# A change to a kernel

A Trainium2 kernel in Tile for eight cores. Each change is traced through the code before it is run; then its result is given, and at the end why.

## The inputs

From the reference program:

~~~python
kernel_name = 'mk_conv_preact_d4_conv_nhwc16_8ad157'
~~~

The reference program's inputs, by name, type and shape, before any split over the cores:

~~~text
x: bfloat16 [4, 32, 32, 16]
L0_conv_M: bfloat16 [32, 32, 1, 32, 32, 1]
L0_conv_W: bfloat16 [32, 32, 1, 32, 32, 1]
L0_conv_G: bfloat16 [32, 32, 3, 3, 16, 16]
L1_conv_M: bfloat16 [32, 32, 1, 32, 32, 1]
L1_conv_W: bfloat16 [32, 32, 1, 32, 32, 1]
L1_conv_G: bfloat16 [32, 32, 3, 3, 16, 16]
L2_conv_W0: bfloat16 [64, 16]
L2_conv_b0: bfloat16 [16]
L2_conv_W1: bfloat16 [80, 16]
L2_conv_b1: bfloat16 [16]
L2_conv_W2: bfloat16 [48, 16]
L2_conv_b2: bfloat16 [16]
L3_conv_M: bfloat16 [32, 32, 1, 32, 32, 1]
L3_conv_Wp: bfloat16 [32, 32, 1, 32, 32, 1]
L3_conv_G: bfloat16 [32, 32, 3, 3, 16, 16]
~~~

## The kernel

This version passes the check below.

~~~python
import numpy as np
import concourse.bass as bass
from concourse import mybir
BF = mybir.dt.bfloat16
F32 = mybir.dt.float32
U32 = mybir.dt.uint32
A = mybir.AluOpType
AF = mybir.ActivationFunctionType
AX = mybir.AxisListType
ALL = [list(range(8))]
def input_shard_spec():
    ax = ("core_a", "core_b", "hbm")
    d = {"x": (None, ax, None, None)}
    for l, names in ((0, "MWG"), (1, "MWG"), (3, ("M", "Wp", "G"))):
        for n in names:
            d[f"L{l}_conv_{n}"] = (ax, None, None, None, None, None)
    return d
def consts():
    p = np.arange(128)
    ident = np.eye(128, dtype=np.float32)
    c = p % 16
    pair = ((c[:, None] // 2) == (c[None, :] // 2)) & ((p[:, None] // 16) == (p[None, :] // 16))
    pair = pair.astype(np.float32) / 2048.0
    return np.concatenate([ident, pair], axis=1)
def consts2():
    p = np.arange(128)
    jb, op = p // 32, (p // 16) % 2
    sgn = np.where(op == 0, 1.0, -1.0)[:, None]
    mA = np.stack([jb == 0, jb == 2], 1)
    mB = np.stack([jb == 1, jb == 3], 1)
    mC = np.stack([jb < 0, jb == 1], 1)
    gi, gh = p // 32, (p // 16) % 2
    gm = (gi[:, None, None] == np.arange(4)[None, :, None]) & (gh[:, None, None] == np.arange(2)[None, None, :])
    rm = jb[:, None] == np.arange(4)[None, :]
    j = 8 * jb[:, None, None] + np.arange(8)[None, None, :]
    m2 = j >= np.arange(32)[None, :, None]
    parts = [sgn, mA, mB, mC, gm.reshape(128, 8), rm, m2.reshape(128, 256), -sgn]
    return np.concatenate([np.asarray(q, np.float32) for q in parts], axis=1)
def rowmasks():
    i, j = np.arange(32)[:, None], np.arange(32)[None, :]
    fill = np.where(j >= i, 3e38, -1e30)
    rst = np.where(j > i, 3e38, -3e38)
    return np.stack([fill, rst], 0).reshape(2, 8, 128).transpose(1, 0, 2).astype(np.float32).copy()
def kernel(tc, ins, outs):
    nc = tc.nc
    out = outs[0]
    LAYERS = [("L0_conv_M", "L0_conv_W", "L0_conv_G"), ("L1_conv_M", "L1_conv_W", "L1_conv_G"), ("L3_conv_M", "L3_conv_Wp", "L3_conv_G")]
    cpool = tc.tile_pool(name="cpool", bufs=1)
    wpool = tc.tile_pool(name="wpool", bufs=2)
    work = tc.tile_pool(name="work", bufs=3)
    dram = tc.tile_pool(name="dram", bufs=2, space=bass.MemoryType.DRAM)
    psum = tc.tile_pool(name="psum", bufs=7, space=bass.MemoryType.PSUM)
    with cpool as cp, wpool as wp, work as wk, psum as pp, tc.tile_pool(name="mpsum", bufs=1, space=bass.MemoryType.PSUM) as mp, dram as dp, tc.manual_schedule():
        serial = [0]
        born = {}
        def live(v):
            assert serial[0] - born[id(v)][0] <= 6, serial[0] - born[id(v)][0]
            return v
        def ps(shape, dt=F32):
            v = ps_(shape, dt)
            serial[0] += 1
            born[id(v)] = (serial[0], v)
            return v
        def ps_(shape, dt):
            n = 1
            for s in shape[1:]:
                n *= s
            t = pp.tile([128, 2048 // mybir.dt.size(dt)], dt, name="blk", tag="blk")
            v = t[: shape[0], :n]
            if len(shape) == 3:
                v = v.rearrange("p (a b) -> p a b", a=shape[1])
            elif len(shape) == 4:
                v = v.rearrange("p (a b c) -> p a b c", a=shape[1], b=shape[2])
            return v
        pid = nc.partition_id()
        misc = mp.tile([128, 512], F32, name="misc")
        cst_np, cst2_np = consts(), consts2()
        rmk_np = rowmasks()
        cst_d = nc.inline_tensor(cst_np)
        cst2_d = nc.inline_tensor(cst2_np)
        rmk_d = nc.inline_tensor(rmk_np)
        cst = cp.tile([128, cst_np.shape[1]], F32, name="cst")
        cst2 = cp.tile([128, cst2_np.shape[1]], F32, name="cst2")
        rmk = cp.tile([128, 2, 128], F32, name="rmk")
        ident, pair = cst[:, 0:128], cst[:, 128:256]
        sgn, mA, mB, mC = cst2[:, 0:1], cst2[:, 1:3], cst2[:, 3:5], cst2[:, 5:7]
        gmask, rmask, mask2, nsgn = cst2[:, 7:15], cst2[:, 15:19], cst2[:, 19:275], cst2[:, 275:276]
        identb = cp.tile([128, 128], BF, name="identb")
        mhalf = cp.tile([128, 1], F32, name="mhalf")
        epst = cp.tile([128, 1], F32, name="epst")
        xr = [cp.tile([128, 8, 16], F32, name=f"xr{b}") for b in range(4)]
        xin = cp.tile([128, 4, 16], BF, name="xin")
        XF = 1160
        X1 = [cp.tile([128, XF], BF, name=f"X1_{b}") for b in range(4)]
        X2 = [cp.tile([128, XF], BF, name=f"X2_{b}") for b in range(4)]
        X0 = [cp.tile([64, XF], BF, name=f"X0_{b}") for b in range(4)]
        send = [cp.tile([64, 4, 34], BF, name=f"send{i}") for i in range(4)]
        inpT = [cp.tile([128, 8, 16], BF, name=f"inpT{b}") for b in range(4)]
        stg = [cp.tile([128, 8, 2], F32, name=f"stg{b}") for b in range(4)]
        g5s = [cp.tile([128, 5, 2048], BF, name=f"g5_{i}") for i in range(2)]
        r4s = [cp.tile([128, 8, 32], F32, name=f"r4_{b}") for b in range(4)]
        rm4s = [cp.tile([128, 33, 8], BF, name=f"rm4_{b}") for b in range(4)]
        wfs = [cp.tile([128, 4, 128], BF, name=f"wf{s}") for s in range(2)]
        mask2b = cp.tile([128, 256], BF, name="mask2b")
        every = [cp.tile([128, 8, 16], BF, name=f"every{b}") for b in range(4)]
        pace = [None]
        def sdma(o, i):
            d = nc.sync.dma_start(o, i)
            if pace[0] is not None:
                tc.add_manual_dep(d.ins, pace[0].ins.name, mybir.DependencyInfo(mybir.DependencyClass.Sync, mybir.DependencyReason.SCHED_ONLY), reason="pace")
        def load_layer(li, res):
            mn, wn, gn = LAYERS[li]
            gt = wp.tile([128, 9, 256], BF, name="gt")
            gsrc = ins[gn][:, :, :, :, :, :].rearrange("h w a b c f -> (h w) (a b) (c f)")
            for k in range(3):
                sdma(gt[:, 3 * k : 3 * k + 3], gsrc[:, 3 * k : 3 * k + 3])
            mt = wp.tile([128, 1024], BF, name="mt")
            wb = wp.tile([128, 1024], BF, name="wb")
            if li:
                yield 2.4
            sdma(mt[:], ins[mn][:, :, :, :, :, :].rearrange("h w a y x d -> (h w) (a y x d)"))
            sdma(wb[:], ins[wn][:, :, :, :, :, :].rearrange("h w a y x d -> (h w) (a y x d)"))
            g5 = g5s[li % 2]
            if li:
                yield 2.4
            gf = gt[:].rearrange("p t x -> p (t x)")
            gtT = wp.tile([128, 18, 128], BF, name="gtT")
            gd = dp.tile([9, 256, 128], BF, name="gd")
            gv = gd[:].rearrange("t (u p) i -> p (t u) i", u=2)
            cen = gf[:, 1024 : 1024 + 272].rearrange("p (c f) -> p c f", f=17)[:, :, 0]
            nc.vector.tensor_scalar(out=cen, in0=cen, scalar1=-1.0, scalar2=None, op0=A.add)
            for g in range(3):
                pm = ps([128, 6, 128], BF)
                for k in range(6):
                    nc.tensor.transpose(pm[:, k, :], gf[:, 128 * (6 * g + k) : 128 * (6 * g + k) + 128], identb[:])
                o = gtT[:, 6 * g : 6 * g + 6, :]
                if g == 1:
                    nc.vector.tensor_copy(o, pm)
                else:
                    nc.scalar.activation(o, pm, AF.Copy)
                sdma(gv[:, 6 * g : 6 * g + 6], o)
                if li:
                    yield 3.2
            for hf in range(2 if li == 0 else 1):
                cs = slice(1024 * hf, 1024 * hf + 1024) if li == 0 else slice(0, 2048)
                n = cs.stop - cs.start
                for p5, h, tap in [(0, 0, 0), (0, 1, 1), (3, 0, 2), (1, 0, 3), (1, 1, 4), (3, 1, 5), (2, 0, 6), (2, 1, 7), (4, 0, 8)]:
                    sdma(g5[h::2, p5, cs], gd[tap].rearrange("(c f) i -> c (f i)", f=16)[:, cs].unsqueeze(0).broadcast_to([4, 16, n]))
                    if li:
                        yield 2.4
                if li == 0:
                    yield 0
            MT = wp.tile([128, 8, 128], BF, name="MT")
            pmt = ps([128, 8, 128], BF)
            for k in range(8):
                nc.tensor.transpose(pmt[:, k, :], mt[:, 128 * k : 128 * k + 128], identb[:])
            nc.scalar.activation(MT[:], live(pmt), AF.Copy)
            res.update(wb=wb, g5=g5, MT=MT)
        L2W = {}
        def load_l2():
            W0, W1, W2 = ins["L2_conv_W0"], ins["L2_conv_W1"], ins["L2_conv_W2"]
            b0, b1, b2 = ins["L2_conv_b0"], ins["L2_conv_b1"], ins["L2_conv_b2"]
            nc.sync.dma_start(cst2[:], cst2_d[:, :])
            nc.sync.dma_start(rmk[:], rmk_d[bass.ds(pid, 1), :, :].broadcast_to([128, 2, 128]))
            stb = cp.tile([128, 7, 16], BF, name="stb")
            for k, src in enumerate([W0[0:32, :], W0[32:64, :], W1[16:48, :], W1[48:80, :], W2[16:48, :]]):
                nc.sync.dma_start(stb[:, k, :], src.unsqueeze(0).broadcast_to([4, 32, 16]))
            for k, src in ((5, W1[0:16, :]), (6, W2[0:16, :])):
                nc.sync.dma_start(stb[:, k, :], src.unsqueeze(0).broadcast_to([8, 16, 16]))
            bb = cp.tile([128, 2], BF, name="bb")
            nc.sync.dma_start(bb[:, 0:1], b0[:].unsqueeze(0).broadcast_to([8, 16]).unsqueeze(2))
            nc.sync.dma_start(bb[:, 1:2], b1[:].unsqueeze(0).broadcast_to([8, 16]).unsqueeze(2))
            b2t = cp.tile([1, 16], BF, name="b2t")
            nc.sync.dma_start(b2t[:], b2[:].unsqueeze(0))
            yield 12.0
            nc.vector.tensor_copy(mask2b[:], mask2)
            ones = cp.tile([1, 128], BF, name="ones")
            nc.vector.memset(ones[:], 1.0)
            for b in range(4):
                nc.vector.memset(rm4s[b][:, 32, :], 0.0)
            bf32 = cp.tile([128, 2], F32, name="bf32")
            nc.vector.tensor_copy(bf32[:], bb[:])
            sg = cp.tile([128, 5, 16], BF, name="sg")
            nc.vector.tensor_scalar(out=sg[:], in0=stb[:, 0:5, :], scalar1=sgn, scalar2=None, op0=A.mult)
            yield 0.8
            def bc(k):
                return sg[:, k, :].unsqueeze(1).unsqueeze(1)
            wr = []
            for s, k in ((0, 1), (1, 3)):
                trip = []
                for n, m in (("A", mA), ("B", mB), ("C", mC)):
                    w = cp.tile([128, 4, 2, 16], BF, name=f"wr{s}{n}")
                    nc.vector.tensor_tensor(out=w[:], in0=bc(k).broadcast_to([128, 4, 2, 16]), in1=m.unsqueeze(1).unsqueeze(3).broadcast_to([128, 4, 2, 16]), op=A.mult)
                    trip.append(w)
                    yield 0.8
                wr.append(trip)
            wf = []
            for s, k in ((0, 0), (1, 2)):
                w = wfs[s]
                for i in range(4):
                    nc.vector.tensor_copy(w[:, i, 32 * i : 32 * i + 32].rearrange("p (a b) -> p a b", a=2), sg[:, k, :].unsqueeze(1).broadcast_to([128, 2, 16]))
                wf.append(w)
                yield 0.8
            wg = []
            gm = gmask.rearrange("p (i n) -> p i n", n=2)
            for n in range(2):
                w = cp.tile([128, 4, 2, 16], BF, name=f"wg{n}")
                nc.vector.tensor_tensor(out=w[:], in0=stb[:, 5, :].unsqueeze(1).unsqueeze(1).broadcast_to([128, 4, 2, 16]), in1=gm[:, :, n].unsqueeze(2).unsqueeze(3).broadcast_to([128, 4, 2, 16]), op=A.mult)
                wg.append(w)
                yield 0.8
            L2W.update(wr=wr, wf=wf, wg=wg, w2a=stb[:, 6, :], w2r=sg[:, 4, :], b=bf32, b2=b2t, ones=ones)
        def bcast(dst_tile, pairs, stream):
            with tc.collective(replica_groups=ALL, shared_outs=[t[:] for t in dst_tile], sems=1, stream=stream) as cc:
                (r,) = cc.sems
                n = 0
                for d, s in pairs:
                    n += cc.remote_dma_broadcast_einops(d, s, remote_sem=r, repeat="R p f -> S p R f")
                cc.wait_inc(r, n, acquire=[t[:] for t in dst_tile])
        def stats(b, res, rows=False):
            T = misc[:, 128 * (b % 2) : 128 * (b % 2) + 128]
            nc.tensor.matmul(T, lhsT=xr[b][:].rearrange("p r c -> p (r c)"), rhs=ident, start=True, stop=True)
            Tr = wk.tile([128, 128], F32, name=f"Tr{b}", bufs=1)
            junk = wk.tile([128, 128], BF, name=f"junks{b}", bufs=1)
            st = wk.tile([128, 2], F32, name=f"st{b}", bufs=1)
            nc.scalar.activation(Tr[:], T, AF.Copy, accum_out=st[:, 0:1])
            nc.scalar.activation(junk[:], T, AF.Square, accum_out=st[:, 1:2])
            if rows:
                s2 = wk.tile([128, 128], F32, name=f"s2{b}", bufs=1)
                nc.vector.scalar_tensor_tensor(out=s2[:], in0=T, scalar=sgn, in1=rmk[:, 0, :], op0=A.mult, op1=A.min)
                s3 = wk.tile([128, 4, 32], F32, name=f"s3{b}", bufs=1)
                nc.vector.tensor_tensor_scan(out=s3[:].rearrange("p i j -> p (i j)"), data0=rmk[:, 1, :], data1=s2[:], initial=-1e30, op0=A.min, op1=A.max)
                s4 = wk.tile([128, 4, 8], F32, name=f"s4{b}", bufs=1)
                for jb in range(4):
                    q = slice(32 * jb, 32 * jb + 32)
                    nc.vector.tensor_copy(s4[q], s3[q, :, 8 * jb : 8 * jb + 8])
                yield 1.2
                bcast([stg[b], r4s[b]], [(stg[b][:], st[:]), (r4s[b][:], s4[:].rearrange("p i j -> p (i j)"))], b % 2)
            else:
                yield 0.8
                bcast([stg[b]], [(stg[b][:], st[:])], b % 2)
            yield RT
            pst = misc[:, 256 + 16 * b : 272 + 16 * b]
            nc.tensor.matmul(pst, lhsT=pair, rhs=stg[b][:].rearrange("p r s -> p (r s)"), start=True, stop=True)
            m = wk.tile([128, 2], F32, name=f"m{b}", bufs=1)
            nc.vector.tensor_reduce(out=m[:], in_=pst.rearrange("p (r s) -> p s r", s=2), op=A.add, axis=AX.X)
            v = wk.tile([128, 1], F32, name=f"v{b}", bufs=1)
            yield 0.4
            nc.vector.scalar_tensor_tensor(out=v[:], in0=m[:, 0:1], scalar=m[:, 0:1], in1=m[:, 1:2], op0=A.mult, op1=A.subtract)
            yield 0.4
            nc.vector.tensor_scalar(out=v[:], in0=v[:], scalar1=0.0, scalar2=-1.0, op0=A.min, op1=A.mult)
            yield 1.2
            rs = wk.tile([128, 1], F32, name=f"rs{b}", bufs=1)
            nc.gpsimd.tensor_tensor(out=v[:], in0=v[:], in1=epst[:], op=A.add)
            nc.gpsimd.tensor_tensor(out=rs[:], in0=v[:], in1=mhalf[:], op=A.pow)
            if rows:
                rf = r4s[b][:].rearrange("p r f -> p (r f)")
                for d in (8, 16, 32, 64, 128):
                    nc.vector.tensor_tensor(out=rf[:, 0 : 256 - d], in0=rf[:, 0 : 256 - d], in1=rf[:, d:256], op=A.max)
                    yield 0.4
            yield POW
            nb = wk.tile([128, 1], F32, name=f"nb{b}", bufs=1)
            nc.vector.scalar_tensor_tensor(out=nb[:], in0=m[:, 0:1], scalar=nsgn if rows else -1.0, in1=rs[:], op0=A.mult, op1=A.mult)
            res.update(Tr=Tr, rs=rs, nb=nb)
        def exchange(b):
            res = {}
            yield from stats(b, res)
            Tr, rs, nb = res["Tr"], res["rs"], res["nb"]
            sb = send[b]
            yield 0.4
            nc.scalar.activation(sb[:, :, 1:33], Tr[0:64, :].rearrange("p (y x) -> p y x", y=4), AF.Identity, bias=nb[0:64, :], scale=rs[0:64, :])
            yield D2P
            pT = misc[:, 320 + 16 * b : 336 + 16 * b]
            for y in range(4):
                nc.tensor.matmul(pT[32 * y : 32 * y + 32, :], lhsT=sb[0:16, y, 1:33], rhs=identb[0:16, 0:16], start=True, stop=True, tile_position=(0, 32 * y))
            mT = wk.tile([128, 16], BF, name=f"mT{b}", bufs=1)
            nc.vector.tensor_copy(mT[:], pT)
            yield 0.8
            sbf = sb[:].rearrange("p y x -> p (y x)")
            bcast([X0[b], inpT[b]], [(X0[b][:, 34 : 34 + 1088].rearrange("p (R f) -> p R f", R=8), sbf), (inpT[b][:], mT[:])], b % 2)
            src = X0[b][:, 34 : 34 + 1088]
            for d in (X1[b][0::2, 34 : 34 + 1088], X1[b][1::2, 33 : 33 + 1088], X2[b][0::2, 34 : 34 + 1088], X2[b][1::2, 0:1088]):
                nc.sync.dma_start(d, src)
            yield XARR
        def l2(b):
            res = {}
            yield from stats(b, res, True)
            rs, nb = res["rs"], res["nb"]
            rb = wk.tile([128, 256], BF, name=f"rb{b}", bufs=1)
            yield 0.4
            nc.scalar.activation(rb[:], r4s[b][:].rearrange("p r f -> p (r f)"), AF.Identity, bias=nb[:], scale=rs[:])
            yield 0.8
            rm = rm4s[b]
            nc.vector.tensor_tensor(out=rm[:, 0:32, :].rearrange("p i j -> p (i j)"), in0=rb[:], in1=mask2b[:], op=A.mult)
            yield 0.4
            F2 = wk.tile([128, 4, 4, 8], BF, name=f"F2{b}", bufs=1)
            nc.vector.tensor_tensor(out=F2[:], in0=rm[:, bass.ds(pid * 4, 4), :].unsqueeze(2).broadcast_to([128, 4, 4, 8]), in1=rmask.unsqueeze(1).unsqueeze(3).broadcast_to([128, 4, 4, 8]), op=A.mult)
            yield D2P
            def dp_mm(s, g):
                Ps = [ps([128, 512]) for _ in range(2)]
                Wa, Wb_, Wc = L2W["wr"][s]
                for n in range(2):
                    pv = Ps[n][:, 0:289].rearrange("p (k j) -> p k j", j=17)
                    ks = slice(16 * n, 16 * n + 17)
                    def fl(w):
                        return w[:].rearrange("p a b c -> p (a b c)")
                    nc.tensor.matmul(pv[:, :, 1:9], lhsT=fl(Wa), rhs=rm[:, ks, :], start=True, stop=False)
                    nc.tensor.matmul(pv[:, :, 9:17], lhsT=fl(Wb_), rhs=rm[:, ks, :], start=False, stop=False)
                    nc.tensor.matmul(pv[:, :, 0:1], lhsT=fl(Wc), rhs=rm[:, ks, 7:8], start=False, stop=False)
                    i0, k0 = (0, 1) if n == 0 else (15, 0)
                    kn = 17 - k0
                    for i in range(4):
                        nc.tensor.matmul(
                            pv[:, k0:17, :], lhsT=L2W["wf"][s][:, i, :],
                            rhs=F2[:, i].rearrange("p a b -> p (a b)")[:, i0 : i0 + kn].unsqueeze(2).broadcast_to([128, kn, 17]),
                            start=False, stop=(g is None and i == 3),
                        )
                    if g is not None:
                        nc.tensor.matmul(pv, lhsT=fl(L2W["wg"][n]), rhs=g[:].unsqueeze(2).broadcast_to([128, 17, 17]), start=False, stop=True)
                return Ps
            g = None
            for s in range(2):
                P = dp_mm(s, g)
                yield 0.8
                gm2 = wk.tile([128, 2, 17], F32, name=f"gm2{b}", bufs=1)
                for n in range(2):
                    nc.vector.tensor_reduce(out=gm2[:, n, :], in_=live(P[n])[:, 0:289].rearrange("p (k j) -> p j k", j=17), op=A.max, axis=AX.X)
                gm = wk.tile([128, 17], F32, name=f"gm{b}", bufs=1)
                nc.vector.tensor_tensor(out=gm[:], in0=gm2[:, 0, :], in1=gm2[:, 1, :], op=A.max)
                yield 0.8
                g = wk.tile([128, 17], BF, name=f"g{b}", bufs=1)
                nc.scalar.activation(g[:], gm[:], AF.Sigmoid, bias=L2W["b"][:, s : s + 1])
                yield 1.6
            F1 = wk.tile([128, 4, 2, 16], BF, name=f"F1{b}", bufs=1)
            nc.vector.tensor_tensor(out=F1[:], in0=g[:, 1:17].unsqueeze(1).unsqueeze(1).broadcast_to([128, 4, 2, 16]), in1=gmask.rearrange("p (i n) -> p i n", n=2).unsqueeze(3).broadcast_to([128, 4, 2, 16]), op=A.mult)
            yield 0.8
            yield 0.8
            po = misc[:, 384 + 16 * b : 400 + 16 * b]
            nc.tensor.matmul(po, lhsT=F1[:].rearrange("p a b c -> p (a b c)"), rhs=L2W["w2a"], start=True, stop=False)
            nc.tensor.matmul(po, lhsT=F2[:].rearrange("p a b c -> p (a b c)"), rhs=L2W["w2r"], start=False, stop=False)
            nc.tensor.matmul(po, lhsT=L2W["ones"][:], rhs=L2W["b2"][:], start=False, stop=True)
            so = wk.tile([128, 16], F32, name=f"so{b}", bufs=1)
            nc.scalar.activation(so[:], po, AF.Sigmoid)
            yield 0.8
            nc.vector.tensor_tensor(out=xr[b][:], in0=xr[b][:], in1=so[:].unsqueeze(1).broadcast_to([128, 8, 16]), op=A.add)
        def final(b):
            mine = wk.tile([128, 16], BF, name=f"mine{b}", bufs=1)
            nc.vector.tensor_copy(mine[:], xr[b][:, 0, :])
            bcast([every[b]], [(every[b][:], mine[:])], b % 2)
            yield 0.8
            nc.sync.dma_start(out[b].rearrange("(r h) w c -> (h w) r c", r=8), every[b][:])
        D2P, RT, POW, FIN, XARR, STEP = 2.2, 4.2, 2.2, 1.6, 5.0, 0.42
        chains = []
        now = [0.0]
        def run_ready():
            for c in sorted(chains, key=lambda c: c[2]):
                if c[2] <= now[0] + 1e-9:
                    d = next(c[0], "end")
                    if d == "end":
                        chains.remove(c)
                    else:
                        c[2] = now[0] + d
        def add(gen, key, delay=0.0):
            chains.append([gen, key, now[0] + delay])
        def tick():
            now[0] += STEP
            run_ready()
        def drain(key):
            if any(c[1] == key for c in chains):
                flush(0)
            while any(c[1] == key for c in chains):
                now[0] = max(now[0], min(c[2] for c in chains))
                run_ready()
        def finish_conv(li, b, acc, lw):
            while any(q[1] is acc for q in pend):
                yield 0.4
            yield FIN
            po = misc[:, 384 + 16 * b : 400 + 16 * b]
            for r in range(8):
                nc.tensor.matmul(po, lhsT=lw["MT"][:, r, :], rhs=inpT[b][:, r, :], start=(r == 0), stop=(r == 7))
            am = wk.tile([128, 16], F32, name=f"am{b}", bufs=1)
            nc.vector.tensor_tensor(out=am[:], in0=acc[:, 1, :], in1=po, op=A.add)
            yield 0.4
            nc.vector.tensor_tensor(out=am[:], in0=am[:], in1=acc[:, 0, :], op=A.add)
            yield 0.4
            nc.vector.tensor_tensor(out=xr[b][:], in0=xr[b][:], in1=am[:].unsqueeze(1).broadcast_to([128, 8, 16]), op=A.add)
            yield D2P
            if li == 1:
                yield from l2(b)
                yield D2P
            if li < 2:
                yield from exchange(b)
            else:
                yield from final(b)
        pend = []
        def flush(keep):
            while len(pend) > keep:
                pr, acc, t, q = pend.pop(0)
                ja = wk.tile([128, 1024], BF, name="ja", bufs=3)
                o = 1 if q.start else 0
                nc.scalar.activation(ja[:, q], pr[:, q], AF.Copy, scale=-1.0, accum_out=acc[:, o, t : t + 1])
        SKEW = [0, 1, 2, 4]
        ORDER = [(0, 0), (0, 1), (0, 2), (1, 0), (0, 3), (1, 1), (1, 2), (1, 3), (2, 0), (2, 1), (2, 2), (2, 3)]
        units = [(li, b, u) for li, b in ORDER for u in range(8)]
        banks, rls, accs = {}, {}, {}
        def emit(U, r, s):
            li, b, u = units[U]
            lw = lws[li]
            t, half = 2 * u + r % 2, r // 2
            if s == 0:
                banks[U, r] = ps([128, 512])
                if u == 0 and r == 0:
                    accs[li, b] = wk.tile([128, 2, 16], F32, name=f"acc{b}", bufs=2)
                    nc.gpsimd.memset(accs[li, b][:, 1, :], 0.0)
            acc = accs[li, b]
            sec = X2[b] if s == 3 else X1[b]
            off = half * 16 * 34 + (34 * s if s < 3 else 2 if s == 3 else 2 * 34 + 2)
            rhs = sec[32 * r : 32 * r + 32, off : off + 544].rearrange("p (y x) -> p y x", x=34)[:, :, 0:32]
            bank = banks[U, r]
            nc.tensor.matmul(bank, lhsT=lw["g5"][32 * r : 32 * r + 32, s, 128 * t : 128 * t + 128], rhs=rhs, start=(s == 0), stop=(s == 4), tile_position=(32 * r, 0))
            if s < 4:
                return
            del banks[U, r]
            wb = lw["wb"][:, 512 * half : 512 * half + 512]
            if r % 2 == 0 or (u % 2 == 0 and half == 0):
                jd = wk.tile([128, 512], BF, name="jd", bufs=6)
                nc.vector.scalar_tensor_tensor(out=jd[:], in0=bank, scalar=0.0, in1=wb, op0=A.min, op1=A.mult, accum_out=acc[:, half, t : t + 1])
            else:
                full = u % 2 == 1
                if not full or half == 0:
                    rls[U] = wk.tile([128, 1024], BF, name="rl", bufs=4)
                rl = rls[U]
                pace[0] = nc.scalar.activation(rl[:, 512 * half : 512 * half + 512], bank, AF.Relu, scale=-1.0)
                if half == 1:
                    del rls[U]
                    q = slice(0 if full else 512, 1024)
                    pr = wk.tile([128, 1024], BF, name="pr", bufs=4)
                    nc.gpsimd.tensor_tensor(out=pr[:, q], in0=rl[:, q], in1=lw["wb"][:, q], op=A.mult)
                    flush(2)
                    pend.append((pr, acc, t, q))
            if u == 7 and r == 3:
                add(finish_conv(li, b, acc, lw), ("E", li + 1, b), 0.1)
        def run_units():
            tail = None
            for U, (li, b, u) in enumerate(units):
                if u == 0:
                    busy = any(c[1] in (("E", li, b), ("W", li)) for c in chains) or (li == 0 and b == 3)
                    if busy and tail is not None:
                        for k in range(5, 5 + SKEW[3]):
                            for r in range(4):
                                if 0 <= k - SKEW[r] <= 4:
                                    emit(tail, r, k - SKEW[r])
                            tick()
                        tail = None
                    drain(("W", li))
                    drain(("E", li, b))
                    if (li, b) in ((0, 0), (1, 1)):
                        add(load_layer(li + 1, lws[li + 1]), ("W", li + 1))
                    if b == 1 and li == 0:
                        add(load_l2(), ("W2",))
                    if li == 0 and b == 3:
                        drain(("W2",))
                for k in range(5):
                    for r in range(4):
                        pp_ = k - SKEW[r]
                        if pp_ >= 0:
                            emit(U, r, pp_)
                        elif tail is not None:
                            emit(tail, r, pp_ + 5)
                    tick()
                tail = U
            for k in range(5, 5 + SKEW[3]):
                for r in range(4):
                    if 0 <= k - SKEW[r] <= 4:
                        emit(tail, r, k - SKEW[r])
                tick()
        nc.scalar.dma_start(xin[:], ins["x"][:, :, :, :].rearrange("b h w c -> (h w) b c"))
        nc.sync.dma_start(cst[:], cst_d[:, :])
        nc.gpsimd.memset(mhalf[:], -0.5)
        nc.gpsimd.memset(epst[:], 1e-5)
        for b in range(4):
            nc.gpsimd.memset(send[b][:], 0.0)
        nc.vector.tensor_copy(identb[:], ident)
        for b in range(4):
            nc.vector.tensor_copy(xr[b][:], xin[:, b, :].unsqueeze(1).broadcast_to([128, 8, 16]))
        lws = [{}, {}, {}]
        for w in wfs:
            nc.gpsimd.memset(w[:].bitcast(U32), 0)
        e0 = exchange(0)
        next(e0)
        next(e0)
        for i in range(2):
            nc.gpsimd.memset(g5s[i][:, 4, :].bitcast(U32), 0)
        l0 = load_layer(0, lws[0])
        next(l0)
        for b in range(4):
            nc.gpsimd.memset(X1[b][:].bitcast(U32), 0)
            if b == 0:
                nc.gpsimd.memset(X2[b][:].bitcast(U32), 0)
            else:
                nc.vector.memset(X2[b][:].bitcast(U32), 0)
        add(e0, ("E", 0, 0), 0.1)
        for b in range(1, 4):
            add(exchange(b), ("E", 0, b), 3.0 + b)
        drain(("E", 0, 0))
        add(l0, ("W", 0))
        drain(("W", 0))
        run_units()
        while chains:
            drain(chains[0][1])
~~~

## The check

Each version is built for the chip and then run in the instruction-level simulator with its race detector on. The run must end, and the outputs must be finite and agree with the reference within bounds. A version can fail by a data race, a semaphore race, a deadlock, NaN or inf, wrong values, a read of memory that it has not written, or a refusal by the build. The simulator fills memory that was never written with NaN and refuses most reads of bytes that still belong to an earlier tile. Tile gives a tile its slot at its first write; tiles of one tag take their slots in the order in which the code first writes them, while other ready work may be reordered; a deadlock over slots is found when the kernel is built.

## Change 1, to the kernel above

~~~diff
--- before.py
+++ after.py
@@ -18,10 +18,8 @@
 def consts():
     p = np.arange(128)
     ident = np.eye(128, dtype=np.float32)
-    c = p % 16
-    pair = ((c[:, None] // 2) == (c[None, :] // 2)) & ((p[:, None] // 16) == (p[None, :] // 16))
-    pair = pair.astype(np.float32) / 2048.0
-    return np.concatenate([ident, pair], axis=1)
+    gsel = ((p[:, None] % 16) // 2 == np.arange(8)[None, :]).astype(np.float32)
+    return np.concatenate([ident, gsel], axis=1)
 def consts2():
     p = np.arange(128)
     jb, op = p // 32, (p // 16) % 2
@@ -82,13 +80,16 @@
         cst = cp.tile([128, cst_np.shape[1]], F32, name="cst")
         cst2 = cp.tile([128, cst2_np.shape[1]], F32, name="cst2")
         rmk = cp.tile([128, 2, 128], F32, name="rmk")
-        ident, pair = cst[:, 0:128], cst[:, 128:256]
+        ident, gsel = cst[:, 0:128], cst[:, 128:136]
         sgn, mA, mB, mC = cst2[:, 0:1], cst2[:, 1:3], cst2[:, 3:5], cst2[:, 5:7]
         gmask, rmask, mask2, nsgn = cst2[:, 7:15], cst2[:, 15:19], cst2[:, 19:275], cst2[:, 275:276]
         identb = cp.tile([128, 128], BF, name="identb")
-        mhalf = cp.tile([128, 1], F32, name="mhalf")
-        epst = cp.tile([128, 1], F32, name="epst")
-        xr = [cp.tile([128, 8, 16], F32, name=f"xr{b}") for b in range(4)]
+        mhalf = cp.tile([128, 9], F32, name="mhalf")
+        invn = cp.tile([128, 128], F32, name="invn")
+        xr = [cp.tile([128, 16], F32, name=f"xr{b}") for b in range(4)]
+        sq = [cp.tile([128, 16], F32, name=f"sq{b}") for b in range(4)]
+        xrep = [cp.tile([128, 8, 16], F32, name=f"xrep{b}") for b in range(4)]
+        ps2 = [cp.tile([128, 2, 8], F32, name=f"ps2{b}") for b in range(4)]
         xin = cp.tile([128, 4, 16], BF, name="xin")
         XF = 1160
         X1 = [cp.tile([128, XF], BF, name=f"X1_{b}") for b in range(4)]
@@ -96,7 +97,7 @@
         X0 = [cp.tile([64, XF], BF, name=f"X0_{b}") for b in range(4)]
         send = [cp.tile([64, 4, 34], BF, name=f"send{i}") for i in range(4)]
         inpT = [cp.tile([128, 8, 16], BF, name=f"inpT{b}") for b in range(4)]
-        stg = [cp.tile([128, 8, 2], F32, name=f"stg{b}") for b in range(4)]
+        stg = [cp.tile([128, 8, 16], F32, name=f"stg{b}") for b in range(4)]
         g5s = [cp.tile([128, 5, 2048], BF, name=f"g5_{i}") for i in range(2)]
         r4s = [cp.tile([128, 8, 32], F32, name=f"r4_{b}") for b in range(4)]
         rm4s = [cp.tile([128, 33, 8], BF, name=f"rm4_{b}") for b in range(4)]
@@ -218,12 +219,20 @@
                 cc.wait_inc(r, n, acquire=[t[:] for t in dst_tile])
         def stats(b, res, rows=False):
             T = misc[:, 128 * (b % 2) : 128 * (b % 2) + 128]
-            nc.tensor.matmul(T, lhsT=xr[b][:].rearrange("p r c -> p (r c)"), rhs=ident, start=True, stop=True)
+            q2 = ps2[b]
+            nc.vector.tensor_tensor(out=sq[b][:], in0=xr[b][:], in1=xr[b][:], op=A.mult)
+            nc.vector.tensor_reduce(out=q2[:, 0, :], in_=xr[b][:].rearrange("p (g q) -> p g q", q=2), op=A.add, axis=AX.X)
+            nc.vector.tensor_reduce(out=q2[:, 1, :], in_=sq[b][:].rearrange("p (g q) -> p g q", q=2), op=A.add, axis=AX.X)
+            nc.vector.tensor_copy(xrep[b][:], xr[b][:].unsqueeze(1).broadcast_to([128, 8, 16]))
+            yield D2P
+            pst = misc[:, 256 + 16 * b : 272 + 16 * b]
+            nc.tensor.matmul(pst, lhsT=invn[:], rhs=q2[:].rearrange("p s g -> p (s g)"), start=True, stop=True)
+            nc.tensor.matmul(T, lhsT=xrep[b][:].rearrange("p r c -> p (r c)"), rhs=ident, start=True, stop=True)
             Tr = wk.tile([128, 128], F32, name=f"Tr{b}", bufs=1)
-            junk = wk.tile([128, 128], BF, name=f"junks{b}", bufs=1)
-            st = wk.tile([128, 2], F32, name=f"st{b}", bufs=1)
-            nc.scalar.activation(Tr[:], T, AF.Copy, accum_out=st[:, 0:1])
-            nc.scalar.activation(junk[:], T, AF.Square, accum_out=st[:, 1:2])
+            st = wk.tile([128, 16], F32, name=f"st{b}", bufs=1)
+            nc.scalar.activation(st[:], pst, AF.Copy)
+            if not rows:
+                nc.scalar.activation(Tr[:], T, AF.Copy)
             if rows:
                 s2 = wk.tile([128, 128], F32, name=f"s2{b}", bufs=1)
                 nc.vector.scalar_tensor_tensor(out=s2[:], in0=T, scalar=sgn, in1=rmk[:, 0, :], op0=A.mult, op1=A.min)
@@ -239,41 +248,43 @@
                 yield 0.8
                 bcast([stg[b]], [(stg[b][:], st[:])], b % 2)
             yield RT
-            pst = misc[:, 256 + 16 * b : 272 + 16 * b]
-            nc.tensor.matmul(pst, lhsT=pair, rhs=stg[b][:].rearrange("p r s -> p (r s)"), start=True, stop=True)
-            m = wk.tile([128, 2], F32, name=f"m{b}", bufs=1)
-            nc.vector.tensor_reduce(out=m[:], in_=pst.rearrange("p (r s) -> p s r", s=2), op=A.add, axis=AX.X)
-            v = wk.tile([128, 1], F32, name=f"v{b}", bufs=1)
-            yield 0.4
-            nc.vector.scalar_tensor_tensor(out=v[:], in0=m[:, 0:1], scalar=m[:, 0:1], in1=m[:, 1:2], op0=A.mult, op1=A.subtract)
-            yield 0.4
-            nc.vector.tensor_scalar(out=v[:], in0=v[:], scalar1=0.0, scalar2=-1.0, op0=A.min, op1=A.mult)
-            yield 1.2
-            rs = wk.tile([128, 1], F32, name=f"rs{b}", bufs=1)
-            nc.gpsimd.tensor_tensor(out=v[:], in0=v[:], in1=epst[:], op=A.add)
+            m = wk.tile([128, 2, 9], F32, name=f"m{b}", bufs=1)
+            nc.vector.tensor_reduce(out=m[:, :, 1:9], in_=stg[b][:].rearrange("p r (s g) -> p s g r", s=2), op=A.add, axis=AX.X)
+            v = wk.tile([128, 9], F32, name=f"v{b}", bufs=1)
+            yield 0.4
+            jp = wk.tile([128, 2, 8], F32, name=f"jp{b}", bufs=1)
+            for k in range(2):
+                nc.vector.scalar_tensor_tensor(out=jp[:, k, :], in0=m[:, k, 1:9], scalar=1.0, in1=gsel, op0=A.mult, op1=A.mult, accum_out=m[:, k, 0:1])
+            yield 0.4
+            nc.vector.tensor_tensor(out=v[:], in0=m[:, 0, :], in1=m[:, 0, :], op=A.mult)
+            yield 0.4
+            nc.vector.tensor_tensor(out=v[:], in0=m[:, 1, :], in1=v[:], op=A.subtract)
+            yield 0.4
+            nc.vector.tensor_scalar(out=v[:], in0=v[:], scalar1=0.0, scalar2=1e-5, op0=A.max, op1=A.add)
+            yield 0.8
+            rs = wk.tile([128, 9], F32, name=f"rs{b}", bufs=1)
             nc.gpsimd.tensor_tensor(out=rs[:], in0=v[:], in1=mhalf[:], op=A.pow)
             if rows:
                 rf = r4s[b][:].rearrange("p r f -> p (r f)")
                 for d in (8, 16, 32, 64, 128):
                     nc.vector.tensor_tensor(out=rf[:, 0 : 256 - d], in0=rf[:, 0 : 256 - d], in1=rf[:, d:256], op=A.max)
                     yield 0.4
+            else:
+                d = wk.tile([128, 16], F32, name=f"d{b}", bufs=1)
+                nc.vector.tensor_tensor(out=d[:].rearrange("p (g q) -> p g q", q=2), in0=xr[b][:].rearrange("p (g q) -> p g q", q=2), in1=m[:, 0, 1:9].unsqueeze(2).broadcast_to([128, 8, 2]), op=A.subtract)
+                res["d"] = d
             yield POW
             nb = wk.tile([128, 1], F32, name=f"nb{b}", bufs=1)
-            nc.vector.scalar_tensor_tensor(out=nb[:], in0=m[:, 0:1], scalar=nsgn if rows else -1.0, in1=rs[:], op0=A.mult, op1=A.mult)
+            nc.vector.scalar_tensor_tensor(out=nb[:], in0=m[:, 0, 0:1], scalar=nsgn if rows else -1.0, in1=rs[:, 0:1], op0=A.mult, op1=A.mult)
             res.update(Tr=Tr, rs=rs, nb=nb)
         def exchange(b):
             res = {}
             yield from stats(b, res)
             Tr, rs, nb = res["Tr"], res["rs"], res["nb"]
             sb = send[b]
-            yield 0.4
-            nc.scalar.activation(sb[:, :, 1:33], Tr[0:64, :].rearrange("p (y x) -> p y x", y=4), AF.Identity, bias=nb[0:64, :], scale=rs[0:64, :])
-            yield D2P
-            pT = misc[:, 320 + 16 * b : 336 + 16 * b]
-            for y in range(4):
-                nc.tensor.matmul(pT[32 * y : 32 * y + 32, :], lhsT=sb[0:16, y, 1:33], rhs=identb[0:16, 0:16], start=True, stop=True, tile_position=(0, 32 * y))
             mT = wk.tile([128, 16], BF, name=f"mT{b}", bufs=1)
-            nc.vector.tensor_copy(mT[:], pT)
+            nc.vector.tensor_tensor(out=mT[:].rearrange("p (g q) -> p g q", q=2), in0=res["d"][:].rearrange("p (g q) -> p g q", q=2), in1=rs[:, 1:9].unsqueeze(2).broadcast_to([128, 8, 2]), op=A.mult)
+            nc.scalar.activation(sb[:, :, 1:33], Tr[0:64, :].rearrange("p (y x) -> p y x", y=4), AF.Identity, bias=nb[0:64, :], scale=rs[0:64, 0:1])
             yield 0.8
             sbf = sb[:].rearrange("p y x -> p (y x)")
             bcast([X0[b], inpT[b]], [(X0[b][:, 34 : 34 + 1088].rearrange("p (R f) -> p R f", R=8), sbf), (inpT[b][:], mT[:])], b % 2)
@@ -287,7 +298,7 @@
             rs, nb = res["rs"], res["nb"]
             rb = wk.tile([128, 256], BF, name=f"rb{b}", bufs=1)
             yield 0.4
-            nc.scalar.activation(rb[:], r4s[b][:].rearrange("p r f -> p (r f)"), AF.Identity, bias=nb[:], scale=rs[:])
+            nc.scalar.activation(rb[:], r4s[b][:].rearrange("p r f -> p (r f)"), AF.Identity, bias=nb[:], scale=rs[:, 0:1])
             yield 0.8
             rm = rm4s[b]
             nc.vector.tensor_tensor(out=rm[:, 0:32, :].rearrange("p i j -> p (i j)"), in0=rb[:], in1=mask2b[:], op=A.mult)
@@ -341,10 +352,10 @@
             so = wk.tile([128, 16], F32, name=f"so{b}", bufs=1)
             nc.scalar.activation(so[:], po, AF.Sigmoid)
             yield 0.8
-            nc.vector.tensor_tensor(out=xr[b][:], in0=xr[b][:], in1=so[:].unsqueeze(1).broadcast_to([128, 8, 16]), op=A.add)
+            nc.vector.tensor_tensor(out=xr[b][:], in0=xr[b][:], in1=so[:], op=A.add)
         def final(b):
             mine = wk.tile([128, 16], BF, name=f"mine{b}", bufs=1)
-            nc.vector.tensor_copy(mine[:], xr[b][:, 0, :])
+            nc.vector.tensor_copy(mine[:], xr[b][:])
             bcast([every[b]], [(every[b][:], mine[:])], b % 2)
             yield 0.8
             nc.sync.dma_start(out[b].rearrange("(r h) w c -> (h w) r c", r=8), every[b][:])
@@ -374,19 +385,13 @@
             while any(q[1] is acc for q in pend):
                 yield 0.4
             yield FIN
-            po = misc[:, 384 + 16 * b : 400 + 16 * b]
-            for r in range(8):
-                nc.tensor.matmul(po, lhsT=lw["MT"][:, r, :], rhs=inpT[b][:, r, :], start=(r == 0), stop=(r == 7))
-            am = wk.tile([128, 16], F32, name=f"am{b}", bufs=1)
-            nc.vector.tensor_tensor(out=am[:], in0=acc[:, 1, :], in1=po, op=A.add)
-            yield 0.4
-            nc.vector.tensor_tensor(out=am[:], in0=am[:], in1=acc[:, 0, :], op=A.add)
-            yield 0.4
-            nc.vector.tensor_tensor(out=xr[b][:], in0=xr[b][:], in1=am[:].unsqueeze(1).broadcast_to([128, 8, 16]), op=A.add)
-            yield D2P
+            nc.vector.tensor_tensor(out=xr[b][:], in0=xr[b][:], in1=acc[:, 0, :], op=A.add)
+            yield 0.4
+            nc.vector.tensor_tensor(out=xr[b][:], in0=xr[b][:], in1=acc[:, 1, :], op=A.add)
+            yield 0.4
             if li == 1:
                 yield from l2(b)
-                yield D2P
+                yield 0.4
             if li < 2:
                 yield from exchange(b)
             else:
@@ -412,6 +417,13 @@
                     accs[li, b] = wk.tile([128, 2, 16], F32, name=f"acc{b}", bufs=2)
                     nc.gpsimd.memset(accs[li, b][:, 1, :], 0.0)
             acc = accs[li, b]
+            if s == 0 and r == 0 and u in (5, 6):
+                po = misc[:, 384 + 16 * b : 400 + 16 * b]
+                if u == 5:
+                    for q in range(8):
+                        nc.tensor.matmul(po, lhsT=lw["MT"][:, q, :], rhs=inpT[b][:, q, :], start=(q == 0), stop=(q == 7))
+                else:
+                    nc.vector.tensor_tensor(out=xr[b][:], in0=xr[b][:], in1=po, op=A.add)
             sec = X2[b] if s == 3 else X1[b]
             off = half * 16 * 34 + (34 * s if s < 3 else 2 if s == 3 else 2 * 34 + 2)
             rhs = sec[32 * r : 32 * r + 32, off : off + 544].rearrange("p (y x) -> p y x", x=34)[:, :, 0:32]
@@ -476,16 +488,17 @@
         nc.scalar.dma_start(xin[:], ins["x"][:, :, :, :].rearrange("b h w c -> (h w) b c"))
         nc.sync.dma_start(cst[:], cst_d[:, :])
         nc.gpsimd.memset(mhalf[:], -0.5)
-        nc.gpsimd.memset(epst[:], 1e-5)
+        nc.gpsimd.memset(invn[:], 1.0 / 2048.0)
         for b in range(4):
             nc.gpsimd.memset(send[b][:], 0.0)
         nc.vector.tensor_copy(identb[:], ident)
         for b in range(4):
-            nc.vector.tensor_copy(xr[b][:], xin[:, b, :].unsqueeze(1).broadcast_to([128, 8, 16]))
+            nc.vector.tensor_copy(xr[b][:], xin[:, b, :])
         lws = [{}, {}, {}]
         for w in wfs:
             nc.gpsimd.memset(w[:].bitcast(U32), 0)
         e0 = exchange(0)
+        next(e0)
         next(e0)
         next(e0)
         for i in range(2):
~~~

### Trace

1. Hunks in the diff's order.
 - `consts`: `pair` (128 columns) gives way to `gsel` (8 columns), so `cst` is 136 columns wide.
 - Tiles: `mhalf` becomes [128,9]; `epst` is dropped; `invn` [128,128], `sq`, `xrep` and `ps2` are new; `xr` shrinks from [128,8,16] to [128,16]; `stg` grows to [128,8,16].
 - `stats`, first half: pair sums on the vector engine, two matmuls into `misc` (`pst` and `T`), `st` [128,16], and `Tr` written only when `not rows`.
 - `stats`, second half: `m` [128,2,9], `jp`, `v` and `rs` [128,9], `d` [128,16]; the `pair` matmul is gone.
 - `exchange`: `mT` comes from `d` and `rs`; the `pT` matmuls go.
 - `l2`, `final`: scale slice, `xr` shapes.
 - `finish_conv` and `emit`: the `MT` matmuls move to u == 5, and the add into `xr` to u == 6.
 - Start-up: `invn` memset, `xr` copy, a third `next(e0)`.

2. Meaning of the statistics. There are 16 channels in pairs, so 8 groups, and a group holds 2·1024 = 2048 values over eight cores. `q2[:, 0, g]` is the sum of two channels at one position, and `q2[:, 1, g]` is the sum of their squares. `lhsT=invn[:]` is all 1/2048, so every output partition of `pst` receives the sum over 128 positions divided by 2048, in order (s g). `st` copies it, the broadcast fills `stg[b][p, R, :]`, and the reduce over `"p r (s g) -> p s g r"` adds eight cores. `m[:, 0, 1+g]` is the mean and `m[:, 1, 1+g]` the mean square. Scale and layout agree.

3. Does column 0 hold the right group for each channel partition? `gsel[p, g]` is 1 where (p % 16)//2 == g. At p = 0 this is g = 0, at p = 37 (channel 5) g = 2, at p = 127 g = 7. `accum_out=m[:, k, 0:1]` sums `m*1.0*gsel` over g, giving that group's value. T's partitions are (r c), so p % 16 is the channel. The accumulator form is the one `jd` relies on, with op1 mult and a summed result. Column 0 is written for k = 0 and 1 before `v` reads all nine columns. The main write goes to `jp`, so input columns 1..8 and accumulator column 0 do not overlap.

4. Sign and epsilon. The old code formed mean² − E, then min 0 and times −1, then added `epst`. The new code forms `m[:, 1, :] - v`, then `op0=A.max, op1=A.add` with 0.0 and 1e-5. The results are equal. `mhalf` is nine wide and fully memset, so the pow reads written bytes. With `epst` gone, one GpSimd instruction remains on `v`, and its producer is the vector engine, so Tile orders it by semaphore.

5. Shapes of the remote write. `stg[b][:]` is [128,8,16] and `st[:]` is [128,16], which fits `"R p f -> S p R f"` with f = 16. The acquire list still names `stg[b]`. The old reader on the tensor engine is replaced by a vector reduce emitted after `yield RT`, so the next broadcast into `stg[b]` follows a tracked reader in program order.

6. PSUM bank `misc`. `pst` with start=True is followed at once by T with start=True in the same bank. Does the second destroy the first? The Trainium skill's PSUM page says that first_mm clears the written bits over bank and quadrants, not the data. `pst` is at columns 256+16b, T at 0..255, and `pst` is a finished single-matmul group, so its data stays for `nc.scalar.activation(st[:], pst, AF.Copy)`. T is read straight after, by `Tr` or by `s2`, with no yield between. Another chain with the same b % 2 therefore cannot overwrite T first in program order.

7. Are accumulation groups in `misc` interleaved? The moved loop `for q in range(8)` issues eight matmuls to `po` inside one `emit` call, and generators run only in `tick`. The l2 group of three also has no yield inside. No first_mm can fall between members of a group. PE writes against vector and scalar reads of the one tile `misc` are ordered by Tile's dependencies on its single bank.

8. Can `po` be overwritten between u = 5 and u = 6? Ticks in between let other chains run. They write T, `pst` for any b, or `po` of l2(b'), at 384+16b'. For the same b, l2 runs only from `finish_conv(1, b)`, under key ("E", 2, b). That chain is drained before unit (2, b, 0) and added only after u == 7 of (1, b). So columns 384+16b hold the sum until the add at u == 6, and other starts clear only bits.

9. Inputs at u == 5. `lw["MT"]` is put in by `res.update(wb=wb, g5=g5, MT=MT)`, the last act of the loader, and `drain(("W", li))` ran at u == 0. `inpT[b]` is filled by the exchange drained by `drain(("E", li, b))`. Both exist for li = 0, 1 and 2.

10. Is `xr[b]` changed too early? The add of `po` at u == 6 comes after the exchange that read `xr` for `q2`, `xrep` and `d`, all drained at u == 0. `finish_conv` is added at u == 7, r == 3, s == 4, so it adds `acc[:, 0, :]` and `acc[:, 1, :]` afterwards. The total is the same three terms once each. `acc` is fully defined as before: half 0 by accumulators, half 1 memset then partly accumulated.

11. `mT`. Formerly it was the transpose of normalised `sb[0:16]`, position by channel. Now it is (xr − mean)·rs with group columns 1..8 broadcast over q = 2, also position by channel, rounded to bf16. `d` is stored only in the `else` branch, and `exchange` calls stats with rows False. `res["d"]` is therefore present when read.

12. `Tr` in the rows case is created but never written, and `l2` takes only `rs` and `nb` from the dictionary. No access reads it. A slot is given at the first write, so this tile takes none. The printed code shows no refusal for an untouched tile.

13. Operand rules. GpSimd touches `v`, `mhalf`, `rs` and the `invn` memset, all SBUF. Vector instructions with PSUM input (`s2`, and the add of `po`) have one PSUM tensor each. The new matmuls are fp32 by fp32 (`invn` with `q2`, `xrep` with `ident`) or bf16 pairs as moved. `out=m[:, :, 1:9]` is [128,2,8] against an input of [128,2,8,8], consistent for axis X. All two-input vector instructions start at partition 0 on both inputs.

14. Start-up. exchange(0) now yields D2P, then 0.8, then RT. Three `next(e0)` calls end after the broadcast, where two ended before. `invn` is memset, `cst` loaded and `xr` copied before these calls.

15. PSUM slots and the `live` assertion. The seven `blk` buffers get no new user. The longest bank is r = 3, allocated at k = 4 and read at k = 3 of the next unit, after three later unit allocations. A `dp_mm` adds 2 and a loader transpose 1, giving 6, which seven slots hold. Could the new timing put two `dp_mm` of different b together? Ends of (1,1), (1,2) and (1,3) lie 40 ticks or about 16.8 apart, every l2 has the same delays, and its two `dp_mm` are 3.2 nominal apart. They stay separate. `live(P[0])` sees P[1], about two units' banks and at most a transpose, below 6.

16. In-order queues. Removed yields only move instructions earlier in emission. Each wait's producer is emitted before it: `pst` before `st`, `st` before the broadcast, the broadcast before the reduce. The single-buffer work tags (`st`, `m`, `d`, `jp`) have their last readers emitted before the next round for the same b. No cycle forms.

17. Weighing. The riskiest new access is `po`, held across a unit in the shared bank `misc`. It closes by the drain of ("E", li, b) at u == 0 and by first_mm clearing bits only. The untouched `Tr` is the remaining small doubt. No fault was found, so the forecast is that the version passes.

Verdict before the run: it passes the check (chance of passing: 89 in 100).

### Result

The version passed the check.

## Why change 1 passed

A near version read memory that it had not written, or went out of bounds:

~~~text
concourse.bass_interp.WorkerFailure: Worker process crashed during simulation: 2 (exit code 1), 3 (exit code 1), 4 (exit code 1), 5 (exit code 1), 6 (exit code 1), 7 (exit code 1), 8 (exit code 1)
Worker 2 raised RuntimeError: Attempt to read data for sbuf tensor acc0_366 (id: 90) accessed memory that's partially uninitialized
(The other workers' errors are in this exception's `raised`, and on stderr.)
~~~

From that version to this one:

~~~diff
--- before.py
+++ after.py
@@ -383,9 +383,9 @@
                 run_ready()
         def finish_conv(li, b, acc, lw):
-            yield 0.4
-            nc.vector.tensor_tensor(out=xr[b][:], in0=xr[b][:], in1=acc[:, 0, :], op=A.add)
             while any(q[1] is acc for q in pend):
                 yield 0.4
             yield FIN
+            nc.vector.tensor_tensor(out=xr[b][:], in0=xr[b][:], in1=acc[:, 0, :], op=A.add)
+            yield 0.4
             nc.vector.tensor_tensor(out=xr[b][:], in0=xr[b][:], in1=acc[:, 1, :], op=A.add)
             yield 0.4
~~~

The easiest place to break was the read of `acc[:, 0, :]` in `finish_conv`. Half 0 of `acc` has no memset; only `accs[li, b][:, 1, :]` gets one. Its sixteen columns come one at a time from accumulator outputs: the `jd` instruction writes `acc[:, half, t : t + 1]`, and `flush` writes `acc[:, o, t : t + 1]` with `o = 1 if q.start else 0`. A full product (odd u, r = 3, `q` starting at 0) therefore fills a column of half 0, but only when it is popped from `pend`.

At the last unit that product is appended just before `add(finish_conv(...))`, after `flush(2)`, so it is still queued. `while any(q[1] is acc for q in pend): yield 0.4` holds the generator until `flush` has issued the accumulating activation, and both adds into `xr[b]` follow it.

The near version placed the half 0 add before that loop. `flush(2)` before each append leaves three entries queued, those of u = 5, 6 and 7, and the odd ones belong to half 0. Columns 11 and 15 (t = 2·5 + 1 and 2·7 + 1) were then read with no write issued, and the simulator reported `acc0_366` as "partially uninitialized". The rule comes from the check: a version can fail by a read of memory that it has not written. Tile can only order a read after writes the code has already issued.

On a chip. No chip run of this version is shown, and a pass in the simulator leaves that open.

The trace in hindsight. The forecast was right. Step 10 touched the deciding place, but stopped at "`acc` is fully defined as before: half 0 by accumulators" and never named the `pend` wait that makes it true. Step 17 ranked `po` as riskiest instead; its closure by the u == 0 drain holds.

Step 15 is inexact in "The longest bank is r = 3, allocated at k = 4 and read at k = 3 of the next unit": with `SKEW[3]` = 4 and s = 4 the read is at k = 8, which is k = 3 of the next unit, and that much is right, but each of r = 0, 1, 2 also spans five ticks, so r = 3 only ties with them. Step 7 is false in "generators run only in `tick`": `drain` calls `run_ready` too, and the start-up code calls `next` directly. Its conclusion stands, because neither happens inside an `emit` call. The result settles the doubts over the untouched `Tr` and the seven slots.

To carry over. When a change moves or splits a read of an accumulator tile whose columns are written by a deferred queue, check that the queue's last entry for that tile has been issued before each read, half by half.
